# A change to a kernel

A Trainium2 kernel in raw Bass. Each change is traced through the code before it is run; then its result is given, and at the end why.

## The inputs

From the reference program:

~~~python
kernel_name = 'mk_adj_ffn_d1_adj_256_2a23b2'
~~~

The reference program's inputs, by name, type and shape:

~~~text
x: float32 [16, 1024, 256]
adj: int32 [16, 1024, 1024]
L0_gnn_Wq: float32 [256, 256]
L0_gnn_bq: float32 [256]
L0_gnn_Wk: float32 [256, 256]
L0_gnn_bk: float32 [256]
L0_gnn_Wv: float32 [256, 256]
L0_gnn_bv: float32 [256]
L0_gnn_Wo: float32 [256, 256]
L0_gnn_bo: float32 [256]
L0_ffn_W_gat: float32 [256, 16]
L0_ffn_att_src: float32 [4, 4]
L0_ffn_att_dst: float32 [4, 4]
L0_ffn_b_gat: float32 [16]
L0_ffn_ln_gamma: float32 [16]
L0_ffn_ln_beta: float32 [16]
L0_ffn_W1: float32 [4, 256, 512]
L0_ffn_b1: float32 [4, 512]
L0_ffn_W2: float32 [4, 512, 256]
L0_ffn_b2: float32 [4, 256]
L0_ffn_edge_index: int32 [2, 1048576]
~~~

## The kernel

This version passes the check below. Parts that the changes do not touch are left out, as marked.

~~~python
from contextlib import ExitStack
import concourse.bass as bass
from concourse import mybir
P = 128
H, HD = 8, 32
SCALE = HD ** -0.5
LN_EPS = 1e-5
GC = 16
ROW = 32
MASKED = -1.0e30
LEAK = 0.2
NO_KEY = -1.0e29
ALU = mybir.AluOpType
ACT = mybir.ActivationFunctionType
F32, BF16, I32 = mybir.dt.float32, mybir.dt.bfloat16, mybir.dt.int32
AX_X = mybir.AxisListType.X
N, D = 1024, 256
# ... lines 18 to 20 left out
class Chain:
    def __init__(self, engine, sem):
        self.engine, self.sem, self.count = engine, sem, 0
    def __call__(self, ins):
        self.count += 1
        ins.then_inc(self.sem, 1)
        self.engine.wait_ge(self.sem, self.count)
    def restart(self):
        self.engine.sem_clear(self.sem)
        self.count = 0
    def loop(self, times, body):
        with self.engine.Fori(0, times) as i:
            self.restart()
            body(i)
        self.restart()
M = 16 * N
E = 1048576
EC = E // P
LAST = M - 1
KEY_BIT = 0x40000000
NSEG = 16
SEG, SEG_CAP = EC // NSEG, 72
CL_CAP = 144
HC = 8
ROW_CAP = 672
# ... lines 46 to 49 left out
SLOTS = 768
KT = SLOTS // P
FAR = 4194304.0
STAGES = (("segments", 8), ("rows", 2), ("cells", 3), ("buckets", 1), ("slots", 2))
def attention_phase(nc, d, B):
    with ExitStack() as ctx:
        def sb(name, shape, dt=F32):
            return ctx.enter_context(nc.sbuf_tensor(name, shape, dt))
        def sem(name):
            return ctx.enter_context(nc.semaphore(name))
# ... lines 60 to 64 left out
        ident = sb("ident", [P, P])
# ... lines 66 to 70 left out
        xnT = sb("xnT", [P, 2, N])
# ... lines 72 to 76 left out
        x1 = qf[:, :, :].rearrange("p g (t d) -> p (g t) d", d=D)
# ... lines 78 to 93 left out
        tab = sb("tab", [P, TN, ROW])
        tmp16 = kf[:, 0, 0:TN * GC].rearrange("p (t n) -> p t n", t=TN)
        iota8 = sb("iota8", [P, P, HC], BF16)
        cnt = sb("a_cnt", [P, P])
# ... lines 98 to 101 left out
        dummy = sb("a_dummy", [P, 3])
# ... lines 103 to 105 left out
        MERGED = NBSEG * BSEG_CAP + P
        merged, slots = store[:, 0:MERGED], store[:, MERGED:MERGED + SLOTS]
# ... lines 108 to 112 left out
        live, clamped = qf[:, 0, :], qf[:, 1, :]
# ... lines 114 to 117 left out
        ps = ctx.enter_context(nc.psum_tensor("ps", [P, 8, 512], F32))
        A0 = 6
        O0 = 4
        s_w, s_setup, s_ready = sem("s_w"), sem("s_setup"), sem("s_ready")
# ... lines 122 to 124 left out
        s_x, s_rstd, s_xn, s_tr, s_xnT, s_q, s_k, s_v = (sem("s_" + n) for n in ("x", "rstd", "xn", "tr", "xnT", "q", "k", "v"))
# ... lines 126 to 132 left out
        s_st, s_exp, s_pv, s_o, s_dve = sem("s_st"), sem("s_exp"), sem("s_pv"), sem("s_o"), sem("s_dve")
        s_num, s_den = sem("s_num"), sem("s_den")
        s_stage = sem("s_stage")
        s_edges, s_hot, s_counted, s_added = sem("s_edges"), sem("s_hot"), sem("s_counted"), sem("s_added")
        s_wo, s_x1, s_mv, s_xn2, s_tr2, s_xn2T, s_h, s_tab, s_out = (
# ... lines 138 to 141 left out
        block = ctx.enter_context(nc.Block())
        SORTS = [0, 20, 20, 14, 14, 12, 10, 0, 0]
# ... lines 144 to 147 left out
        HALVES = [3, 3, 3, 3, 2, 2, 0, 0]
# ... lines 149 to 160 left out
        def _(sp):
# ... lines 162 to 176 left out
            for stage, first, end in stages():
                with sp.Fori(first, end) as i:
# ... lines 179 to 185 left out
                    for a in range(4):
                        rows = slice(32 * a, 32 * a + 32)
# ... lines 188 to 207 left out
        def _(pool):
            def setup(n, ins):
                ins.then_inc(s_setup, 1)
                pool.wait_ge(s_setup, n)
# ... lines 212 to 227 left out
            def scatter_keys(b):
                times = ROW_CAP // 16 // 3
                with pool.Fori(0, times) as k:
                    at = bass.ds((b * times + k) * 16, 16)
# ... lines 232 to 263 left out
        def _(act):
            act.wait_ge(s_ready, 1)
            act.wait_ge(s_w, 16 * 13)
            for stage, first, end in stages():
                with act.Fori(first, end) as i:
# ... lines 269 to 295 left out
                    for a in range(4):
                        rows = slice(32 * a, 32 * a + 32)
# ... lines 298 to 325 left out
        def _(dve):
# ... lines 327 to 342 left out
            def place_keys():
                note_left(between, kept)
                bi = kp[:, 0, :, :].rearrange("p g n -> p (g n)").bitcast(I32)[:, 0:ROW_CAP]
                same, rank = (kp[:, n, :, :].rearrange("p g n -> p (g n)").bitcast(F32)[:, 0:ROW_CAP] for n in (1, 2))
                bucket, pos = qf[:, 0, 0:ROW_CAP + 1], qf[:, 1, 0:ROW_CAP]
                low = float(KEY_BIT >> 21)
# ... lines 349 to 366 left out
            for stage, first, end in stages():
# ... lines 368 to 371 left out
                with dve.Fori(first, end) as i:
# ... lines 373 to 413 left out
                    def find(values, out, step):
                        at = out[:, 8 * (step // 2):8 * (step // 2) + 8]
                        link(dve.match_replace(values, at, values, 0.0) if step % 2 else dve.max(at, values))
                    def split_destinations(g):
                        at = slice(g * CL_CAP, (g + 1) * CL_CAP)
# ... lines 419 to 437 left out
                    def segment_step(j, n):
# ... lines 439 to 445 left out
                        done, clamp_steps, live_steps = sum(SORTS[:j]), CL_CAP // 4, SEG_CAP // 4
# ... lines 447 to 554 left out
        def _(pe):
            pe.wait_ge(s_ready, 1)
            pe.wait_ge(s_w, 16 * 13)
            for stage, first, end in stages():
                with pe.Fori(first, end) as i:
# ... lines 560 to 625 left out
                    def weighted_values(j, c):
# ... lines 627 to 633 left out
                        for nh in range(2):
                            for r, lhs in enumerate((vt[:, c, 32 * h:32 * h + 32], ones32[:, :])):
                                at = 64 * nh + 32 * r
# ... lines 637 to 669 left out
                    pe.wait_ge(s_exp, H * TN)
# ... lines 671 to 682 left out
                    pe.wait_ge(s_x1, TN)
                    for t in range(TN):
                        for c in range(2):
                            last = pe.matmul(ps[:, 0, t * GC:(t + 1) * GC], xnT[:, c, t * P:(t + 1) * P], wgat[:, c, :],
# ... lines 687 to 737 stand in the diff
                ins.then_inc(s_setup, 1)
                pool.wait_ge(s_setup, n)
            setup(1, pool.iota(iota[:, :], [[1, P]], base=0, channel_multiplier=0, allow_small_or_imprecise_dtypes=True))
            setup(2, pool.memset(ident[:, :], 0.0))
# ... lines 742 to 747 stand in the diff
            with pool.Fori(0, SLOTS // 32) as i:
                for b in range(2):
                    pool.wait_ge(s_copied, i * 2 + b + 1)
                    pool.tensor_copy(sidx[:, b, :], idx_flat[:, bass.ds(i * 32 + b * 16, 16)]).then_inc(s_stage, 1)
                    pool.wait_ge(s_stage, i * 4 + 2 * b + 1)
                    pool.tensor_tensor(dummy[:, 1 + b:2 + b], dummy[:, 0:1], dummy[:, 0:1], ALU.add).then_inc(s_stage, 1)
                    for c in range(16):
                        pool.indirect_dma_start(stage[:, b, c, :], None, table, bass.IndirectOffsetOnAxis(ap=sidx[:, b, c:c + 1], axis=0),
# ... lines 756 to 770 stand in the diff
            pe.wait_ge(s_idx, 2)
            for n, t in enumerate((idx, low)):
# ... lines 773 to 780 stand in the diff
                        pe.wait_ge(s_sd, 2 * k + n - 7)
                    for hd in range(4):
                        last = pe.transpose(ps[:, (2 * k + n) % 8, hd * P:(hd + 1) * P], G[:, k * P:(k + 1) * P, 16 + 4 * n + hd], ident[:, :])
                    last.then_inc(s_back, 1)
            pe.wait_ge(s_w, 1)
            for k in range(KT):
                for n, t in enumerate((s, f)):
                    if 2 * k + n >= 8:
                        pe.wait_ge(s_bk, 2 * k + n - 7)
                    for hd in range(4):
                        last = pe.transpose(ps[:, (2 * k + n) % 8, hd * P:(hd + 1) * P], t[:, hd, k * P:(k + 1) * P], ident[:, :])
                    last.then_inc(s_back, 1)
            pe.wait_ge(s_w, 2)
            sums = ps[:, :, :].rearrange("p b (c n) -> p (b c) n", n=32)
            with pe.Fori(0, P // 2) as i:
                for b in range(2):
                    pe.wait_ge(s_hot, i * 2 + b + 1)
                    for k in range(KT):
                        last = pe.matmul(sums[:, bass.ds(i * 2 + b, 1), 0:24].rearrange("p a n -> p (a n)"), hot[:, b, k, :],
                                         G[:, bass.ds(i * 2 + (b + k * P), 1), :].rearrange("p a n -> p (a n)"), start=k == 0, stop=k == KT - 1)
                    last.then_inc(s_used, 1)
# ... lines 802 to 833 stand in the diff
                    dve.tensor_copy(t[:, :, k * P:(k + 1) * P], ps[:, (2 * k + n) % 8, :].rearrange("p (h b) -> p h b", h=4)).then_inc(s_sd, 1)
            dve.wait_ge(s_sd, 2 * KT)
            link(dve.tensor_tensor(dd[:, :, :], dd[:, :, :], head[:, None, :].to_broadcast([P, 4, SLOTS]), ALU.mult))
            for hd in range(4):
                dve.tensor_tensor_scan(r[:, hd, :], same[:, :], dd[:, hd, :], 0.0, ALU.mult, ALU.add)
# ... lines 839 to 848 left out
            dve.tensor_tensor(s[:, :, :], s[:, :, :], r[:, :, :], ALU.subtract).then_inc(s_pre, 1)
            link(dve.tensor_tensor(f[:, :, :], f[:, :, :], head[:, None, :].to_broadcast([P, 4, SLOTS]), ALU.mult))
            dve.wait_ge(s_exp, 1)
            dve.memset(dummy2[:, 3:4], 0.0).then_inc(s_w, 1)
            for k in range(KT):
                for n in range(2):
                    dve.wait_ge(s_back, 2 * KT + 2 * k + n + 1)
                    dve.tensor_copy(G[:, k * P:(k + 1) * P, 16 + 4 * n:20 + 4 * n],
                                    ps[:, (2 * k + n) % 8, :].rearrange("p (h b) -> p b h", h=4)).then_inc(s_bk, 1)
            dve.wait_ge(s_bk, 2 * KT)
            dve.tensor_tensor(G[:, :, 0:16].rearrange("p t (h e) -> p t h e", h=4), G[:, :, 0:16].rearrange("p t (h e) -> p t h e", h=4),
                              G[:, :, 16:20][:, :, :, None].to_broadcast([P, SLOTS, 4, 4]), ALU.mult).then_inc(s_w, 1)
            with dve.Fori(0, P // 2) as i:
                for b in range(2):
                    dve.wait_ge(s_used, i * 2 + b + 1)
                    dve.tensor_tensor(hot[:, b, :, :], iota[:, None, :].to_broadcast([P, KT, P]),
                                      lowT[:, :, bass.ds(i * 2 + b, 1)].to_broadcast([P, KT, P]), ALU.is_equal).then_inc(s_hot, 1)
# ... lines 866 to 897 left out
def general_phase(nc, d, edges=E):
    with ExitStack() as ctx:
        def sb(name, shape, dt=F32):
            return ctx.enter_context(nc.sbuf_tensor(name, shape, dt))
        def sem(name):
            return ctx.enter_context(nc.semaphore(name))
        over, flag = sb("g_over", [P, 1]), sb("g_flag", [P, 1], I32)
        ident, low = sb("g_ident", [P, P]), sb("g_low", [P, P])
        cnt = sb("g_cnt", [P, P])
        crow = sb("g_crow", [P, ROW])
        rows = sb("g_rows", [P, P, ROW])
# ... lines 909 to 911 left out
        keep, dst = sb("g_keep", [P, 1]), sb("g_dst", [P, 1])
# ... lines 913 to 915 left out
        eq, pen, t1 = sb("g_eq", [P, P]), sb("g_pen", [P, P]), sb("g_t1", [P, P])
# ... lines 917 to 920 left out
        dummy = sb("g_dummy", [P, 8])
        ps = ctx.enter_context(nc.psum_tensor("g_ps", [P, 3, 512], F32))
        s_in, s_setup, s_flag, s_v, s_pre, s_exp, s_init, s_stored = (
            sem("g_s_" + n) for n in ("in", "setup", "flag", "v", "pre", "exp", "init", "stored"))
        s_e, s_next, s_idx, s_g, s_row, s_vv, s_sum, s_new, s_xx, s_yy, s_pool = (
            sem("g_s_" + n) for n in ("e", "next", "idx", "g", "row", "vv", "sum", "new", "xx", "yy", "pool"))
        s_back, s_sums, s_out = sem("g_s_back"), sem("g_s_sums"), sem("g_s_out")
        block = ctx.enter_context(nc.Block())
# ... lines 929 to 935 left out
        def _(sp):
            sp.dma_start(over[:, :], d.over).then_inc(s_in, 16)
            sp.wait_ge(s_flag, 1)
            overflow = sp.value_load(flag[0:1, 0:1], min_val=0, max_val=1)
            with sp.If(overflow > 0):
                sp.dma_start(cnt[:, :], d.cnt).then_inc(s_in, 16)
                sp.dma_start(rows[:, :, :], by_tile(table)).then_inc(s_in, 16)
                sp.dma_start(crow[:, :], table[LAST:LAST + 1, :].to_broadcast([P, ROW])).then_inc(s_in, 16)
                sp.wait_ge(s_init, 1)
                sp.dma_start(by_tile(d.state), state[:, :, :]).then_inc(s_stored, 16)
                with sp.Fori(0, TILES) as i:
                    sp.wait_ge(s_idx, i * 1 + 1)
                    sp.dma_start(esrc[:, :], column(0, i)).then_inc(s_e, 16)
                    sp.dma_start(edst[:, :], column(1, i)).then_inc(s_e, 16)
                sp.wait_ge(s_new, 16 * TILES + 16)
                sp.dma_start(state[:, :, :], by_tile(d.state)).then_inc(s_back, 16)
                sp.wait_ge(s_back, 16)
                sp.dma_start(d.sums, state[:, :, 0:20]).then_inc(s_out, 16)
                sp.wait_ge(s_out, 16)
        @block.gpsimd
        def _(pool):
            def setup(n, ins):
                ins.then_inc(s_setup, 1)
                pool.wait_ge(s_setup, n)
# ... lines 960 to 988 left out
        def _(act):
            act.wait_ge(s_flag, 1)
            overflow = act.value_load(flag[0:1, 0:1], min_val=0, max_val=1)
            with act.If(overflow > 0):
                act.wait_ge(s_pre, 1)
                act.activation(e3[:, :, 0:8], e3[:, :, 0:8], ACT.Exp).then_inc(s_exp, 1)
                with act.Fori(0, TILES) as i:
                    act.wait_ge(s_xx, i * 1 + 1)
                    act.activation(y[:, :], y[:, :], ACT.Exp).then_inc(s_yy, 1)
        @block.tensor
        def _(pe):
            pe.wait_ge(s_flag, 1)
            overflow = pe.value_load(flag[0:1, 0:1], min_val=0, max_val=1)
            with pe.If(overflow > 0):
                pe.wait_ge(s_setup, 5)
                with pe.Fori(0, TILES) as i:
                    pe.wait_ge(s_idx, i * 1 + 2)
                    pe.transpose(ps[:, 0, 0:P], dst[:, 0:1].to_broadcast([P, P]), ident[:, :]).then_inc(s_row, 1)
                    pe.wait_ge(s_g, i * 32 + 32)
                    for hd in range(4):
                        last = pe.transpose(ps[:, 1, hd * P:(hd + 1) * P], g[:, 16 + hd:17 + hd].to_broadcast([P, P]), ident[:, :])
                    last.then_inc(s_row, 1)
                    pe.wait_ge(s_vv, i * 1 + 1)
                    pe.matmul(ps[:, 2, 0:20], eq[:, :], v[:, :], start=True, stop=True).then_inc(s_sum, 1)
        @block.vector
        def _(dve):
            dve.wait_ge(s_flag, 1)
            overflow = dve.value_load(flag[0:1, 0:1], min_val=0, max_val=1)
            with dve.If(overflow > 0):
# ... lines 1018 to 1049 left out
                def tile(i):
# ... lines 1051 to 1057 left out
                    dve.memset(y[:, 0:1], 0.0).then_inc(s_idx, 1)
# ... lines 1059 to 1068 left out
                    dve.wait_ge(s_g, i * 32 + 32)
# ... lines 1070 to 1074 left out
                    dve.tensor_tensor(y[:, :].rearrange("p (a b) -> p a b", a=2), x[:, 0:8].rearrange("p (a b) -> p a b", a=2),
                                      x[:, None, 8:12].to_broadcast([P, 2, 4]), ALU.subtract).then_inc(s_xx, 1)
# ... lines 1077 to 1079 left out
                    dve.tensor_tensor(v[:, 0:16].rearrange("p (h e) -> p h e", h=4), g[:, 0:16].rearrange("p (h e) -> p h e", h=4),
                                      y[:, 0:4, None].to_broadcast([P, 4, 4]), ALU.mult).then_inc(s_vv, 1)
                    link(dve.tensor_tensor(new[:, 0:16].rearrange("p (h e) -> p h e", h=4), old[:, 0:16].rearrange("p (h e) -> p h e", h=4),
                                           y[:, 4:8, None].to_broadcast([P, 4, 4]), ALU.mult))
                    link(dve.tensor_tensor(new[:, 16:20], old[:, 16:20], y[:, 4:8], ALU.mult))
                    link(dve.tensor_copy(new[:, 24:32], old[:, 24:32]))
                    dve.wait_ge(s_sum, i * 1 + 1)
                    link(dve.tensor_tensor(new[:, 0:20], new[:, 0:20], ps[:, 2, 0:20], ALU.add))
# ... lines 1088 to 1108 stand in the diff
        sq = sb("x_sq", [P, P, GC])
        st = sb("x_st", [P, P, 4])
        score = sb("x_score", [P, P, NE])
        sel = sb("x_sel", [P, P, NE])
# ... lines 1113 to 1131 stand in the diff
        def _(sp):
# ... lines 1133 to 1154 stand in the diff
                ins.then_inc(s_setup, 1)
                pool.wait_ge(s_setup, n)
            setup(1, pool.memset(eps[:, :], LN_EPS))
            setup(2, pool.memset(tri[:, :, :], 1.0))
            setup(3, pool.affine_select(out=tri[:, :, :], in_=tri[:, :, :], compare_op=ALU.is_gt, fill=0.0, base=0,
# ... lines 1160 to 1170 stand in the diff
            act.wait_ge(s_var, 1)
# ... lines 1172 to 1222 stand in the diff
            link(dve.reciprocal(st[:, :, :], st[:, :, :]))
            link(dve.tensor_tensor(agg[:, :, :].rearrange("p t (h e) -> p t h e", h=4), sums[:, :, 0:16].rearrange("p t (h e) -> p t h e", h=4),
                                   st[:, :, :, None].to_broadcast([P, P, 4, 4]), ALU.mult))
            link(dve.tensor_tensor(agg[:, :, :], agg[:, :, :], gpar[:, None, 0, :].to_broadcast([P, P, GC]), ALU.add))
            link(dve.tensor_reduce(st[:, :, 0], agg[:, :, :], AX_X, ALU.add))
# ... lines 1228 to 1231 left out
            dve.tensor_scalar(st[:, :, 1], st[:, :, 1], 1.0 / GC, None, ALU.mult).then_inc(s_var, 1)
            dve.wait_ge(s_std, 1)
# ... lines 1234 to 1247 left out
            link(dve.tensor_scalar(sel[:, :, :], sel[:, :, :], 1.5, None, ALU.is_lt))
            link(dve.tensor_reduce(st[:, :, 0], score[:, :, :], AX_X, ALU.max))
            dve.tensor_tensor(gate[:, :, :], score[:, :, :], wide(st[:, :, 0:1], NE), ALU.subtract).then_inc(s_var, 1)
            dve.wait_ge(s_std, 2)
            link(dve.tensor_tensor(gate[:, :, :], gate[:, :, :], sel[:, :, :], ALU.mult))
# ... lines 1253 to 1278 stand in the diff
    d = Arrays()
    d.x, d.adj, d.out, d.edges = a["x"], a["adj"], out, a["L0_ffn_edge_index"]
    d.wqT, d.wkT, d.wvT, d.woT = a["WqT"], a["WkT"], a["WvT"], a["WoT"]
    d.bq, d.bk, d.bv, d.bo = a["L0_gnn_bq"], a["L0_gnn_bk"], a["L0_gnn_bv"], a["L0_gnn_bo"]
    d.wgat, d.att_src, d.att_dst, d.b_gat = a["L0_ffn_W_gat"], a["L0_ffn_att_src"], a["L0_ffn_att_dst"], a["L0_ffn_b_gat"]
    d.gamma, d.beta = a["L0_ffn_ln_gamma"], a["L0_ffn_ln_beta"]
    d.w1, d.b1, d.w2, d.b2 = a["L0_ffn_W1"], a["L0_ffn_b1"], a["L0_ffn_W2"], a["L0_ffn_b2"]
    d.x1 = scratch("x1_scratch", (16, N, D))
    d.xnT = scratch("xnT_scratch", (16, P, 2, N))
    d.tab = scratch("tab_scratch", (16, N, ROW))
    d.cells = scratch("cells_scratch", (P * CELLS, 1))
    d.slots = scratch("slots_scratch", (P, SLOTS))
    d.cnt = scratch("cnt_scratch", (P, P))
# ... lines 1292 to 1298 stand in the diff
    expert_phase(nc, d)
_INS = ["x", "adj", "L0_gnn_bq", "L0_gnn_bk", "L0_gnn_bv", "L0_gnn_bo", "L0_ffn_W_gat", "L0_ffn_att_src", "L0_ffn_att_dst",
        "L0_ffn_b_gat", "L0_ffn_ln_gamma", "L0_ffn_ln_beta", "L0_ffn_W1", "L0_ffn_b1", "L0_ffn_W2", "L0_ffn_b2", "L0_ffn_edge_index"]
_TRANSPOSED = {"WqT": "L0_gnn_Wq", "WkT": "L0_gnn_Wk", "WvT": "L0_gnn_Wv", "WoT": "L0_gnn_Wo"}
# ... lines 1303 to 1318 left out
~~~

## The check

Each version is built for the chip and then run in the instruction-level simulator with its race detector on. The run must end, and the outputs must be finite and agree with the reference within bounds. A version can fail by a data race, a semaphore race, a deadlock, NaN or inf, wrong values, a read of memory that it has not written, or a refusal by the build. The simulator fills memory that was never written with NaN and refuses most reads of bytes that still belong to an earlier tile. The race detector takes semaphore waits and drains, with what follows from them, as order. Queue order serves between TensorE's matmuls and transposes, except in the row-tile case below; on another engine it does not order a compute instruction's write after an earlier compute instruction's read, whatever the distance. It also counts as data races, when nothing orders them, two engines on one PSUM bank and 32-partition quadrant, reads included; two matmuls from different row tiles of one tiling mode into one bank and quadrant; and two Pool instructions in which different Q7 cores both read or both write the same 16 partitions, the cores being counted from each operand's start partition. A wait on an engine's compute instruction covers its earlier compute instructions. Most reads of SBUF or PSUM bytes last written under another tensor's name are refused, padding included.

## Change 1, to the kernel above

~~~diff
--- before.py
+++ after.py
@@ -687,51 +687,143 @@
                                              start=c == 0, stop=c == 1)
                     last.then_inc(s_h, 1)
                     next_batch(pe, i)
+F = 2 * D
+NE = 4
+FT = F // P
+CHUNK = 512
+CT = CHUNK // P
+BODY = 2 * NE
+EARLY = 8
+class Experts:
+    def __init__(self, nc, ctx, name):
+        def sb(n, shape):
+            return ctx.enter_context(nc.sbuf_tensor(name + n, shape, F32))
+        self.w1, self.w2 = sb("w1", [P, NE, 2, F]), sb("w2", [P, NE, FT, D])
+        self.b1, self.b2 = sb("b1", [P, NE, FT]), sb("b2", [P, NE, D])
+        self.xT = sb("xT", [P, 2, 2, CHUNK])
+        self.hid = sb("hid", [P, 2, FT, CHUNK])
+        self.ps = ctx.enter_context(nc.psum_tensor(name + "ps", [P, 8, 512], F32))
+        self.s_w, self.s_up, self.s_act, self.s_down, self.s_y, self.s_used = (
+            ctx.enter_context(nc.semaphore(name + n)) for n in ("s_w", "s_up", "s_act", "s_down", "s_y", "s_used"))
+        self.s_in = [ctx.enter_context(nc.semaphore(name + n)) for n in ("s_in0", "s_in1")]
+        self.LOADED = 16 * (3 + NE * FT)
+    def load(self, sp, d):
+        sp.dma_start(self.w1[:, :, :, :], d.w1.rearrange("e (c p) f -> p e c f", p=P)).then_inc(self.s_w, 16)
+        sp.dma_start(self.w2[:, :, :, :], d.w2.rearrange("e (c p) n -> p e c n", p=P)).then_inc(self.s_w, 16)
+        sp.dma_start(self.b2[:, :, :].rearrange("p e n -> p (e n)"),
+                     d.b2.rearrange("e n -> (e n)").rearrange("(a n) -> a n", a=1).to_broadcast([P, NE * D])).then_inc(self.s_w, 16)
+        for e in range(NE):
+            for f in range(FT):
+                sp.dma_start(self.b1[:, e, f:f + 1], d.b1[e, f * P:(f + 1) * P].rearrange("(p a) -> p a", a=1)).then_inc(self.s_w, 16)
+    def load_nodes(self, sp, graphs, i, h):
+        sp.wait_ge(self.s_used, i * 2 + h + 1)
+        at = slice(i, i + 1) if isinstance(i, int) else bass.ds(i, 1)
+        sp.dma_start(self.xT[:, h, :, :], graphs[at, :, :, h * CHUNK:(h + 1) * CHUNK].rearrange("a p c n -> p (a c) n"))\
+            .then_inc(self.s_in[h], 16)
+    def begin(self, dve, cells):
+        dve.memset(cells[:, 0:1], 0.0).then_inc(self.s_used, 2)
+        dve.memset(cells[:, 1:2], 0.0).then_inc(self.s_y, 2)
+        dve.memset(cells[:, 2:3], 0.0).then_inc(self.s_down, 2)
+        dve.memset(cells[:, 3:4], 0.0).then_inc(self.s_act, 4)
+    def activate(self, act, i, n):
+        act.wait_ge(self.s_down, i * BODY + n + 1)
+        for f in range(FT):
+            act.wait_ge(self.s_up, (i * BODY + n) * FT + f + 1)
+            act.activation(self.hid[:, n % 2, f, :], self.ps[:, f, :], ACT.Gelu, bias=self.b1[:, n % NE, f:f + 1]).then_inc(self.s_act, 1)
+    def up(self, pe, i, n):
+        h, e = n // NE, n % NE
+        if e == 0:
+            pe.wait_ge(self.s_in[h], i * 16 + 16)
+        for f in range(FT):
+            pe.wait_ge(self.s_act, (i * BODY + n) * FT + f + 1)
+            for c in range(2):
+                last = pe.matmul(self.ps[:, f, :], self.w1[:, e, c, f * P:(f + 1) * P], self.xT[:, h, c, :], start=c == 0, stop=c == 1)
+            last.then_inc(self.s_up, 1)
+        if e == NE - 1:
+            pe.sem_inc(self.s_used, 1)
+    def down(self, pe, i, n):
+        e, at = n % NE, 4 + 2 * (n % 2)
+        pe.wait_ge(self.s_act, (i * BODY + n) * FT + FT + 4)
+        pe.wait_ge(self.s_y, i * BODY + n + 1)
+        for t in range(CT):
+            for f in range(FT):
+                last = pe.matmul(self.ps[:, at + t // 2, (t % 2) * D:(t % 2 + 1) * D], self.hid[:, n % 2, f, t * P:(t + 1) * P],
+                                 self.w2[:, e, f, :], start=f == 0, stop=f == FT - 1)
+        last.then_inc(self.s_down, 1)
+    def graph(self, pe, i):
+        self.up(pe, i, 0)
+        for n in range(BODY):
+            if n + 1 < BODY:
+                self.up(pe, i, n + 1)
+            self.down(pe, i, n)
+    def take(self, dve, y, i, n):
+        at = 4 + 2 * (n % 2)
+        dve.wait_ge(self.s_down, i * BODY + n + 3)
+        return dve.tensor_tensor(y, self.ps[:, at:at + 2, :].rearrange("p b (c n) -> p (b c) n", c=2),
+                                 self.b2[:, None, n % NE, :].to_broadcast([P, CT, D]), ALU.add)
 def message_phase(nc, d):
+    with ExitStack() as ctx:
+        class Slots:
+            pass
+        m = Slots()
+        m.head = ctx.enter_context(nc.sbuf_tensor("m_head", [P, SLOTS], F32))
+        m.same = ctx.enter_context(nc.sbuf_tensor("m_same", [P, SLOTS], F32))
+        m.pen = ctx.enter_context(nc.sbuf_tensor("m_pen", [P, 2, SLOTS], F32))
+        m.lowT = ctx.enter_context(nc.sbuf_tensor("m_lowT", [P, KT, P], F32))
+        m.G = ctx.enter_context(nc.sbuf_tensor("m_G", [P, SLOTS, 24], F32))
+        m.iota = ctx.enter_context(nc.sbuf_tensor("m_iota", [P, P], F32))
+        m.ident = ctx.enter_context(nc.sbuf_tensor("m_ident", [P, P], F32))
+        gather_rows(nc, d, m)
+        sum_messages(nc, d, m)
+def gather_rows(nc, d, m):
     with ExitStack() as ctx:
         def sb(name, shape, dt=F32):
             return ctx.enter_context(nc.sbuf_tensor(name, shape, dt))
         def sem(name):
             return ctx.enter_context(nc.semaphore(name))
+        head, same, pen, lowT, G, iota, ident = m.head, m.same, m.pen, m.lowT, m.G, m.iota, m.ident
+        x = Experts(nc, ctx, "early_")
+        y = sb("m_y", [P, 2, CT, D])
         slots = sb("m_slots", [P, SLOTS])
         ki = sb("m_ki", [P, SLOTS], I32)
         dsti = sb("m_dsti", [P, SLOTS], I32)
         live = sb("m_live", [P, SLOTS])
-        head = sb("m_head", [P, SLOTS])
         dst = sb("m_dst", [P, SLOTS + 2])
         low = sb("m_low", [P, SLOTS])
         idx = sb("m_idx", [P, SLOTS])
-        idxT, lowT = sb("m_idxT", [P, KT, P], I32), sb("m_lowT", [P, KT, P])
-        same = sb("m_same", [P, SLOTS])
-        pen = sb("m_pen", [P, 2, SLOTS])
+        idxT = sb("m_idxT", [P, KT, P], I32)
         sidx = sb("m_sidx", [P, 2, 16], I32)
         stage = sb("m_stage", [P, 2, 16, ROW])
-        G = sb("m_G", [P, SLOTS, 24])
-        s, dd = sb("m_s", [P, 4, SLOTS]), sb("m_d", [P, 4, SLOTS])
-        f, r = sb("m_f", [P, 4, SLOTS]), sb("m_r", [P, 4, SLOTS])
-        hot = sb("m_hot", [P, 2, KT, P])
-        iota = sb("m_iota", [P, P])
-        ident = sb("m_ident", [P, P])
-        rows = sb("m_rows", [P, P, ROW])
-        crow = sb("m_crow", [P, ROW])
-        cnt = sb("m_cnt", [P, P])
-        A = sb("m_A", [P, P, 24])
-        dummy, dummy2 = sb("m_dummy", [P, 3]), sb("m_dummy2", [P, 8])
-        ps = ctx.enter_context(nc.psum_tensor("m_ps", [P, 8, 512], F32))
-        s_in, s_setup, s_v, s_idx, s_tr, s_stage = (sem("m_s_" + n) for n in ("in", "setup", "v", "idx", "tr", "stage"))
+        dummy, dummy2, zeros = sb("m_dummy", [P, 3]), sb("m_dummy2", [P, 8]), sb("m_zeros", [P, 8])
+        ps = x.ps
+        s_in, s_setup, s_v, s_idx, s_tr, s_stage, s_copied = (
+            sem("m_s_" + n) for n in ("in", "setup", "v", "idx", "tr", "stage", "copied"))
         s_g = [sem("m_s_g0"), sem("m_s_g1")]
-        s_copied, s_sd, s_back, s_bk, s_hot, s_used, s_sum, s_pre, s_exp, s_w, s_done, s_out = (
-            sem("m_s_" + n) for n in ("copied", "sd", "back", "bk", "hot", "used", "sum", "pre", "exp", "w", "done", "out"))
+        s_stored = [sem("m_s_st0"), sem("m_s_st1")]
         block = ctx.enter_context(nc.Block())
+        HALVES = SLOTS // 16 // EARLY
+        COPY_AFTER = (1, 2, 3, 5, 6, 7)
+        assert len(COPY_AFTER) == HALVES
         @block.sync
         def _(sp):
             sp.dma_start(slots[:, :], d.slots).then_inc(s_in, 16)
-            sp.dma_start(cnt[:, :], d.cnt).then_inc(s_in, 16)
-            sp.dma_start(rows[:, :, :], d.tab.rearrange("b n c -> (b n) c").rearrange("(t p) c -> p t c", p=P)).then_inc(s_in, 16)
-            sp.dma_start(crow[:, :], d.tab.rearrange("b n c -> (b n) c")[LAST:LAST + 1, :].to_broadcast([P, ROW])).then_inc(s_in, 16)
-            sp.wait_ge(s_done, 1)
-            sp.dma_start(d.sums, A[:, :, 0:20]).then_inc(s_out, 16)
-            sp.wait_ge(s_out, 16)
+            x.load(sp, d)
+            sp.wait_ge(s_setup, 5)
+            for b in range(2):
+                sp.dma_start(d.scrap[:, b * 8:b * 8 + 8], zeros[:, :]).then_inc(s_stored[b], 16)
+            for h in range(2):
+                x.load_nodes(sp, d.xnT, 0, h)
+            with sp.Fori(0, EARLY) as i:
+                for h in range(2):
+                    for n in range(h * NE, h * NE + NE):
+                        sp.wait_ge(x.s_y, i * BODY + n + 3)
+                        sp.dma_start(d.early[bass.ds(i, 1), h, :, n % NE, :, :].rearrange("a p t c -> p (a t) c"), y[:, n % 2, :, :])\
+                            .then_inc(s_stored[n % 2], 16)
+                    x.load_nodes(sp, d.xnT, i + 1, h)
+            for h in range(2):
+                sp.wait_ge(x.s_in[h], 16 * (EARLY + 1))
+            for b in range(2):
+                sp.wait_ge(s_stored[b], 16 * (EARLY * NE + 1))
         @block.gpsimd
         def _(pool):
             def setup(n, ins):
@@ -742,6 +834,7 @@
             setup(3, pool.affine_select(out=ident[:, :], in_=ident[:, :], compare_op=ALU.not_equal, fill=1.0, base=0,
                                         pattern=[[-1, P]], channel_multiplier=1))
             setup(4, pool.memset(dummy[:, :], 0.0))
+            setup(5, pool.memset(zeros[:, :], 0.0))
             pool.wait_ge(s_idx, 3)
             table = d.tab.rearrange("b n c -> (b n) c")
             idx_flat = idxT[:, :, :].rearrange("p k b -> p (k b)")
@@ -756,15 +849,15 @@
                                                 bounds_check=LAST, oob_is_err=False).then_inc(s_g[b], 16)
         @block.scalar
         def _(act):
-            with act.Fori(0, SLOTS // 32) as i:
-                for b in range(2):
-                    act.wait_ge(s_g[b], i * 256 + 256)
-                    act.activation(G[:, bass.ds(i * 32 + b * 16, 16), :], stage[:, b, :, 0:24], ACT.Copy).then_inc(s_copied, 1)
-            act.wait_ge(s_pre, 1)
-            act.activation(s[:, :, :], s[:, :, :], ACT.Exp).then_inc(s_exp, 1)
-            act.wait_ge(s_pre, 2)
-            act.activation(A[:, :, 20:24], A[:, :, 20:24], ACT.Exp).then_inc(s_exp, 1)
-            act.activation(rows[:, :, 20:24], rows[:, :, 20:24], ACT.Exp).then_inc(s_exp, 1)
+            act.wait_ge(x.s_w, x.LOADED)
+            with act.Fori(0, EARLY) as i:
+                for n in range(BODY):
+                    x.activate(act, i, n)
+                    if n in COPY_AFTER:
+                        half = COPY_AFTER.index(n)
+                        act.wait_ge(s_g[half % 2], i * (128 * HALVES) + (half // 2 * 256 + 256))
+                        act.activation(G[:, bass.ds(i * (16 * HALVES) + half * 16, 16), :], stage[:, half % 2, :, 0:24], ACT.Copy)\
+                            .then_inc(s_copied, 1)
         @block.tensor
         def _(pe):
             pe.wait_ge(s_setup, 4)
@@ -773,8 +866,80 @@
                 for k in range(KT):
                     last = pe.transpose(ps[:, 2 * n + k // 4, (k % 4) * P:(k % 4 + 1) * P], t[:, k * P:(k + 1) * P], ident[:, :])
                 last.then_inc(s_tr, 1)
-            pe.wait_ge(s_copied, SLOTS // 16 + 2)
             pe.wait_ge(s_idx, 3)
+            pe.wait_ge(x.s_w, x.LOADED)
+            with pe.Fori(0, EARLY) as i:
+                x.graph(pe, i)
+        @block.vector
+        def _(dve):
+            link = Chain(dve, s_v)
+            dve.wait_ge(s_setup, 4)
+            dve.wait_ge(s_in, 16)
+            link(dve.memset(dst[:, :], -2.0))
+            link(dve.tensor_scalar(ki[:, :], slots[:, :].bitcast(I32), LAST, None, ALU.bitwise_and))
+            link(dve.tensor_scalar(head[:, :], ki[:, :], float(LAST), None, ALU.is_equal))
+            link(dve.tensor_scalar(dsti[:, :], slots[:, :].bitcast(I32), 14, LAST, ALU.logical_shift_right, ALU.bitwise_and))
+            link(dve.tensor_scalar(live[:, :], slots[:, :], 0.0, None, ALU.is_gt))
+            link(dve.scalar_tensor_tensor(out=idx[:, :], in0=dsti[:, :], scalar=-float(LAST), in1=head[:, :], op0=ALU.add, op1=ALU.mult))
+            link(dve.tensor_tensor(idx[:, :], idx[:, :], ki[:, :], ALU.add))
+            link(dve.scalar_tensor_tensor(out=dst[:, 1:SLOTS + 1], in0=dsti[:, :], scalar=1.0, in1=live[:, :], op0=ALU.add, op1=ALU.mult))
+            link(dve.tensor_scalar(dst[:, 1:SLOTS + 1], dst[:, 1:SLOTS + 1], 1.0, None, ALU.subtract))
+            link(dve.tensor_scalar(dsti[:, :], dsti[:, :], P - 1, None, ALU.bitwise_and))
+            link(dve.tensor_scalar(low[:, :], live[:, :], -512.0, 512.0, ALU.mult, ALU.add))
+            link(dve.tensor_tensor(low[:, :], low[:, :], dsti[:, :], ALU.add))
+            link(dve.tensor_tensor(same[:, :], dst[:, 1:SLOTS + 1], dst[:, 0:SLOTS], ALU.is_equal))
+            link(dve.tensor_scalar(pen[:, 0, :], same[:, :], 1.0, -MASKED, ALU.subtract, ALU.mult))
+            link(dve.tensor_tensor(pen[:, 1, :], dst[:, 1:SLOTS + 1], dst[:, 2:SLOTS + 2], ALU.is_equal))
+            link(dve.tensor_scalar(pen[:, 1, :], pen[:, 1, :], 1.0, -MASKED, ALU.subtract, ALU.mult))
+            dve.memset(dummy2[:, 0:1], 0.0).then_inc(s_copied, 2)
+            dve.memset(dummy2[:, 1:2], 0.0).then_inc(s_idx, 2)
+            dve.wait_ge(s_tr, 2)
+            psk = ps[:, 0:4, :].rearrange("p (n b) m -> p n (b m)", n=2)
+            link(dve.tensor_copy(idxT[:, :, :].rearrange("p k b -> p (k b)"), psk[:, 0, 0:SLOTS]))
+            link(dve.tensor_copy(lowT[:, :, :].rearrange("p k b -> p (k b)"), psk[:, 1, 0:SLOTS]))
+            dve.memset(dummy2[:, 2:3], 0.0).then_inc(s_idx, 1)
+            x.begin(dve, dummy2[:, 4:8])
+            dve.wait_ge(x.s_w, x.LOADED)
+            with dve.Fori(0, EARLY) as i:
+                for n in range(BODY):
+                    dve.wait_ge(s_stored[n % 2], i * (16 * NE) + (n // 2 * 16 + 16))
+                    x.take(dve, y[:, n % 2, :, :], i, n).then_inc(x.s_y, 1)
+def sum_messages(nc, d, m):
+    with ExitStack() as ctx:
+        def sb(name, shape, dt=F32):
+            return ctx.enter_context(nc.sbuf_tensor(name, shape, dt))
+        def sem(name):
+            return ctx.enter_context(nc.semaphore(name))
+        head, same, pen, lowT, G, iota, ident = m.head, m.same, m.pen, m.lowT, m.G, m.iota, m.ident
+        s, dd = sb("m_s", [P, 4, SLOTS]), sb("m_d", [P, 4, SLOTS])
+        f, r = sb("m_f", [P, 4, SLOTS]), sb("m_r", [P, 4, SLOTS])
+        hot = sb("m_hot", [P, 2, KT, P])
+        rows = sb("m_rows", [P, P, ROW])
+        crow = sb("m_crow", [P, ROW])
+        cnt = sb("m_cnt", [P, P])
+        A = sb("m_A", [P, P, 24])
+        dummy2 = sb("m_dummy3", [P, 8])
+        ps = ctx.enter_context(nc.psum_tensor("m_ps", [P, 8, 512], F32))
+        s_in, s_v, s_sd, s_back, s_bk, s_hot, s_used, s_pre, s_exp, s_w, s_done, s_out = (
+            sem("n_s_" + n) for n in ("in", "v", "sd", "back", "bk", "hot", "used", "pre", "exp", "w", "done", "out"))
+        block = ctx.enter_context(nc.Block())
+        @block.sync
+        def _(sp):
+            sp.dma_start(cnt[:, :], d.cnt).then_inc(s_in, 16)
+            sp.dma_start(rows[:, :, :], d.tab.rearrange("b n c -> (b n) c").rearrange("(t p) c -> p t c", p=P)).then_inc(s_in, 16)
+            sp.dma_start(crow[:, :], d.tab.rearrange("b n c -> (b n) c")[LAST:LAST + 1, :].to_broadcast([P, ROW])).then_inc(s_in, 16)
+            sp.wait_ge(s_done, 1)
+            sp.dma_start(d.sums, A[:, :, 0:20]).then_inc(s_out, 16)
+            sp.wait_ge(s_out, 16)
+        @block.scalar
+        def _(act):
+            act.wait_ge(s_pre, 1)
+            act.activation(s[:, :, :], s[:, :, :], ACT.Exp).then_inc(s_exp, 1)
+            act.wait_ge(s_pre, 2)
+            act.activation(A[:, :, 20:24], A[:, :, 20:24], ACT.Exp).then_inc(s_exp, 1)
+            act.activation(rows[:, :, 20:24], rows[:, :, 20:24], ACT.Exp).then_inc(s_exp, 1)
+        @block.tensor
+        def _(pe):
             for k in range(KT):
                 for n in range(2):
                     if 2 * k + n >= 8:
@@ -802,32 +967,8 @@
         @block.vector
         def _(dve):
             link = Chain(dve, s_v)
-            dve.wait_ge(s_setup, 4)
-            dve.wait_ge(s_in, 64)
-            link(dve.memset(dst[:, :], -2.0))
-            link(dve.tensor_scalar(ki[:, :], slots[:, :].bitcast(I32), LAST, None, ALU.bitwise_and))
-            link(dve.tensor_scalar(head[:, :], ki[:, :], float(LAST), None, ALU.is_equal))
-            link(dve.tensor_scalar(dsti[:, :], slots[:, :].bitcast(I32), 14, LAST, ALU.logical_shift_right, ALU.bitwise_and))
-            link(dve.tensor_scalar(live[:, :], slots[:, :], 0.0, None, ALU.is_gt))
-            link(dve.scalar_tensor_tensor(out=idx[:, :], in0=dsti[:, :], scalar=-float(LAST), in1=head[:, :], op0=ALU.add, op1=ALU.mult))
-            link(dve.tensor_tensor(idx[:, :], idx[:, :], ki[:, :], ALU.add))
-            link(dve.scalar_tensor_tensor(out=dst[:, 1:SLOTS + 1], in0=dsti[:, :], scalar=1.0, in1=live[:, :], op0=ALU.add, op1=ALU.mult))
-            link(dve.tensor_scalar(dst[:, 1:SLOTS + 1], dst[:, 1:SLOTS + 1], 1.0, None, ALU.subtract))
-            link(dve.tensor_scalar(dsti[:, :], dsti[:, :], P - 1, None, ALU.bitwise_and))
-            link(dve.tensor_scalar(low[:, :], live[:, :], -512.0, 512.0, ALU.mult, ALU.add))
-            link(dve.tensor_tensor(low[:, :], low[:, :], dsti[:, :], ALU.add))
-            link(dve.tensor_tensor(same[:, :], dst[:, 1:SLOTS + 1], dst[:, 0:SLOTS], ALU.is_equal))
-            link(dve.tensor_scalar(pen[:, 0, :], same[:, :], 1.0, -MASKED, ALU.subtract, ALU.mult))
-            link(dve.tensor_tensor(pen[:, 1, :], dst[:, 1:SLOTS + 1], dst[:, 2:SLOTS + 2], ALU.is_equal))
-            link(dve.tensor_scalar(pen[:, 1, :], pen[:, 1, :], 1.0, -MASKED, ALU.subtract, ALU.mult))
-            dve.memset(dummy2[:, 0:1], 0.0).then_inc(s_copied, 2)
             dve.memset(dummy2[:, 6:7], 0.0).then_inc(s_used, 2)
-            dve.memset(dummy2[:, 1:2], 0.0).then_inc(s_idx, 2)
-            dve.wait_ge(s_tr, 2)
-            psk = ps[:, 0:4, :].rearrange("p (n b) m -> p n (b m)", n=2)
-            link(dve.tensor_copy(idxT[:, :, :].rearrange("p k b -> p (k b)"), psk[:, 0, 0:SLOTS]))
-            link(dve.tensor_copy(lowT[:, :, :].rearrange("p k b -> p (k b)"), psk[:, 1, 0:SLOTS]))
-            dve.memset(dummy2[:, 2:3], 0.0).then_inc(s_idx, 1)
+            dve.wait_ge(s_in, 48)
             for k in range(KT):
                 for n, t in enumerate((s, dd)):
                     dve.wait_ge(s_back, 2 * k + n + 1)
@@ -1088,21 +1229,13 @@
                     dve.memset(dummy[:, 6:7], 0.0).then_inc(s_next, 1)
                     dve.wait_ge(s_new, i * 16 + 32)
                 link.loop(TILES, tile)
-F = 2 * D
-NE = 4
-FT = F // P
-CHUNK = 512
-CT = CHUNK // P
 def expert_phase(nc, d):
     with ExitStack() as ctx:
         def sb(name, shape, dt=F32):
             return ctx.enter_context(nc.sbuf_tensor(name, shape, dt))
         def sem(name):
             return ctx.enter_context(nc.semaphore(name))
-        w1 = sb("x_w1", [P, NE, 2, F])
-        w2 = sb("x_w2", [P, NE, FT, D])
-        b1 = sb("x_b1", [P, NE, FT])
-        b2 = sb("x_b2", [P, NE, D])
+        x = Experts(nc, ctx, "late_")
         gpar = sb("x_gpar", [P, 3, GC])
         sums = sb("x_sums", [P, P, 20])
         agg = sb("x_agg", [P, P, GC])
@@ -1113,19 +1246,16 @@
         gate = sb("x_gate", [P, P, NE])
         tri = sb("x_tri", [P, NE, NE])
         eps = sb("x_eps", [P, 1])
-        xT = sb("x_xT", [P, 2, 2, CHUNK])
         res = sb("x_res", [P, 2, CT, D])
-        hid = sb("x_hid", [P, 2, FT, CHUNK])
+        early = sb("x_early", [P, 2, NE, CT, D])
+        res2 = sb("x_res2", [P, 2, CT, D])
         y = sb("x_y", [P, 2, CT, D])
         dummy2, zeros = sb("x_dummy2", [P, 8]), sb("x_zeros", [P, 8])
-        ps = ctx.enter_context(nc.psum_tensor("x_ps", [P, 8, 512], F32))
-        s_w, s_setup, s_v, s_std, s_var, s_gate = (sem("x_s_" + n) for n in ("w", "setup", "v", "std", "var", "gate"))
-        s_in = [sem("x_s_in0"), sem("x_s_in1")]
-        s_up, s_act, s_down, s_y, s_fin = (sem("x_s_" + n) for n in ("up", "act", "down", "y", "fin"))
-        s_out = [sem("x_s_out0"), sem("x_s_out1")]
+        s_w, s_setup, s_v, s_std, s_var = (sem("x_s_" + n) for n in ("w", "setup", "v", "std", "var"))
+        s_added, s_fin, s_fin2 = sem("x_s_added"), sem("x_s_fin"), sem("x_s_fin2")
+        s_res, s_out, s_early = ([sem(f"x_s_{n}0"), sem(f"x_s_{n}1")] for n in ("res", "out", "early"))
         block = ctx.enter_context(nc.Block())
-        NW = 7
-        BODY = 2 * NE
+        NW = 4
         def node_rows(t, b, half):
             return t[bass.ds(b, 1), half * CHUNK:(half + 1) * CHUNK, :].rearrange("a (t p) n -> p (a t) n", p=P)
         @block.sync
@@ -1133,22 +1263,17 @@
             sp.dma_start(sums[:, :, :], d.sums).then_inc(s_w, 16)
             for n, t in enumerate((d.b_gat, d.gamma, d.beta)):
                 sp.dma_start(gpar[:, n, :], t.rearrange("(a n) -> a n", a=1).to_broadcast([P, GC])).then_inc(s_w, 16)
-            sp.dma_start(w1[:, :, :, :], d.w1.rearrange("e (c p) f -> p e c f", p=P)).then_inc(s_w, 16)
-            sp.dma_start(w2[:, :, :, :], d.w2.rearrange("e (c p) n -> p e c n", p=P)).then_inc(s_w, 16)
-            sp.dma_start(b2[:, :, :].rearrange("p e n -> p (e n)"),
-                         d.b2.rearrange("e n -> (e n)").rearrange("(a n) -> a n", a=1).to_broadcast([P, NE * D])).then_inc(s_w, 16)
-            for e in range(NE):
-                for f in range(FT):
-                    sp.dma_start(b1[:, e, f:f + 1], d.b1[e, f * P:(f + 1) * P].rearrange("(p a) -> p a", a=1)).then_inc(s_w, 16)
-            with sp.Fori(0, 16) as i:
+            x.load(sp, d)
+            with sp.Fori(0, 16 - EARLY) as i:
                 for h in range(2):
-                    sp.wait_ge(s_fin, i * 2 + h + 1)
-                    sp.dma_start(xT[:, h, :, :], d.xnT[bass.ds(i, 1), :, :, h * CHUNK:(h + 1) * CHUNK].rearrange("a p c n -> p (a c) n"))\
-                        .then_inc(s_in[h], 16)
-                    sp.wait_ge(s_out[h], i * 16 + 16)
-                    sp.dma_start(res[:, h, :, :], node_rows(d.x1, i, h)).then_inc(s_in[h], 16)
-            sp.wait_ge(s_out[0], 16 * 17)
-            sp.wait_ge(s_out[1], 16 * 17)
+                    x.load_nodes(sp, d.xnT[EARLY:, :, :, :], i, h)
+                    sp.wait_ge(s_out[h], i * 32 + 32)
+                    sp.dma_start(res[:, h, :, :], node_rows(d.x1[EARLY:, :, :], i, h)).then_inc(s_res[h], 16)
+                    sp.dma_start(res2[:, h, :, :], node_rows(d.x1, i, h)).then_inc(s_early[h], 16)
+                    sp.dma_start(early[:, h, :, :, :].rearrange("p e t c -> p (e t c)"),
+                                 d.early[bass.ds(i, 1), h, :, :, :, :].rearrange("a p e t c -> p (a e t c)")).then_inc(s_early[h], 16)
+            for h in range(2):
+                sp.wait_ge(s_out[h], 32 * (17 - EARLY))
         @block.gpsimd
         def _(pool):
             def setup(n, ins):
@@ -1160,11 +1285,14 @@
                                         pattern=[[1, NE], [-1, NE]], channel_multiplier=0))
             setup(4, pool.memset(zeros[:, :], 0.0))
             for h in range(2):
-                pool.dma_start(d.scrap[:, h * 8:h * 8 + 8], zeros[:, :]).then_inc(s_out[h], 16)
-            with pool.Fori(0, 16) as i:
+                pool.dma_start(d.scrap[:, h * 16:h * 16 + 8], zeros[:, :]).then_inc(s_out[h], 16)
+                pool.dma_start(d.scrap[:, h * 16 + 8:h * 16 + 16], zeros[:, :]).then_inc(s_out[h], 16)
+            with pool.Fori(0, 16 - EARLY) as i:
                 for h in range(2):
-                    pool.wait_ge(s_fin, i * 2 + h + 3)
-                    pool.dma_start(node_rows(d.out, i, h), res[:, h, :, :]).then_inc(s_out[h], 16)
+                    pool.wait_ge(s_fin, i * 2 + h + 1)
+                    pool.dma_start(node_rows(d.out[EARLY:, :, :], i, h), res[:, h, :, :]).then_inc(s_out[h], 16)
+                    pool.wait_ge(s_fin2, i * 2 + h + 1)
+                    pool.dma_start(node_rows(d.out, i, h), res2[:, h, :, :]).then_inc(s_out[h], 16)
         @block.scalar
         def _(act):
             act.wait_ge(s_setup, 3)
@@ -1172,51 +1300,21 @@
             act.activation(st[:, :, 2], st[:, :, 1], ACT.Sqrt, bias=eps[:, 0:1]).then_inc(s_std, 1)
             act.wait_ge(s_var, 2)
             act.activation(gate[:, :, :], gate[:, :, :], ACT.Exp).then_inc(s_std, 1)
-            act.wait_ge(s_w, 16 * (NW + 16))
-            with act.Fori(0, 16) as i:
+            act.wait_ge(x.s_w, x.LOADED)
+            with act.Fori(0, 16 - EARLY) as i:
                 for n in range(BODY):
-                    e = n % NE
-                    act.wait_ge(s_down, i * BODY + n + 1)
-                    for f in range(FT):
-                        act.wait_ge(s_up, (i * BODY + n) * FT + f + 1)
-                        act.activation(hid[:, n % 2, f, :], ps[:, f, :], ACT.Gelu, bias=b1[:, e, f:f + 1]).then_inc(s_act, 1)
+                    x.activate(act, i, n)
         @block.tensor
         def _(pe):
-            pe.wait_ge(s_w, 16 * (NW + 16))
-            pe.wait_ge(s_gate, 1)
-            def up(i, n):
-                h, e = n // NE, n % NE
-                if e == 0:
-                    pe.wait_ge(s_in[h], i * 32 + 32)
-                for f in range(FT):
-                    pe.wait_ge(s_act, (i * BODY + n) * FT + f + 1)
-                    for c in range(2):
-                        last = pe.matmul(ps[:, f, :], w1[:, e, c, f * P:(f + 1) * P], xT[:, h, c, :], start=c == 0, stop=c == 1)
-                    last.then_inc(s_up, 1)
-            def down(i, n):
-                e, at = n % NE, 4 + 2 * (n % 2)
-                pe.wait_ge(s_act, (i * BODY + n) * FT + FT + 4)
-                pe.wait_ge(s_y, i * BODY + n + 1)
-                for t in range(CT):
-                    for f in range(FT):
-                        last = pe.matmul(ps[:, at + t // 2, (t % 2) * D:(t % 2 + 1) * D], hid[:, n % 2, f, t * P:(t + 1) * P], w2[:, e, f, :],
-                                         start=f == 0, stop=f == FT - 1)
-                last.then_inc(s_down, 1)
-            with pe.Fori(0, 16) as i:
-                up(i, 0)
-                for n in range(BODY):
-                    if n + 1 < BODY:
-                        up(i, n + 1)
-                    down(i, n)
+            pe.wait_ge(x.s_w, x.LOADED)
+            with pe.Fori(0, 16 - EARLY) as i:
+                x.graph(pe, i)
         @block.vector
         def _(dve):
             link = Chain(dve, s_v)
             dve.wait_ge(s_setup, 3)
-            dve.memset(dummy2[:, 0:1], 0.0).then_inc(s_fin, 2)
-            dve.memset(dummy2[:, 1:2], 0.0).then_inc(s_y, 2)
-            dve.memset(dummy2[:, 2:3], 0.0).then_inc(s_down, 2)
-            dve.memset(dummy2[:, 3:4], 0.0).then_inc(s_act, 4)
-            dve.wait_ge(s_w, 16 * (NW + 16))
+            x.begin(dve, dummy2[:, 4:8])
+            dve.wait_ge(s_w, 16 * NW)
             def wide(x, n):
                 return x.to_broadcast([P, P, n])
             link(dve.tensor_scalar(st[:, :, :], sums[:, :, 16:20], 1e-16, None, ALU.add))
@@ -1253,26 +1351,34 @@
             link(dve.tensor_reduce(st[:, :, 0], gate[:, :, :], AX_X, ALU.add))
             link(dve.reciprocal(st[:, :, 0], st[:, :, 0]))
             link(dve.tensor_tensor(gate[:, :, :], gate[:, :, :], wide(st[:, :, 0:1], NE), ALU.mult))
-            dve.memset(dummy2[:, 4:5], 0.0).then_inc(s_gate, 1)
+            dve.wait_ge(x.s_w, x.LOADED)
             def combine(i):
                 for n in range(BODY):
-                    h, e, at = n // NE, n % NE, 4 + 2 * (n % 2)
+                    h, e = n // NE, n % NE
                     if e == 0:
-                        dve.wait_ge(s_in[h], i * 32 + 32)
-                    dve.wait_ge(s_down, i * BODY + n + 3)
-                    ins = dve.tensor_tensor(y[:, n % 2, :, :], ps[:, at:at + 2, :].rearrange("p b (c n) -> p (b c) n", c=2),
-                                            b2[:, None, e, :].to_broadcast([P, CT, D]), ALU.add)
-                    ins.then_inc(s_y, 1)
-                    dve.wait_ge(s_y, i * BODY + n + 3)
+                        dve.wait_ge(s_res[h], i * 16 + 16)
+                    ins = x.take(dve, y[:, n % 2, :, :], i, n)
+                    ins.then_inc(x.s_y, 1)
+                    dve.wait_ge(x.s_y, i * BODY + n + 3)
                     for t in range(CT):
                         last = dve.scalar_tensor_tensor(out=res[:, h, t, :], in0=y[:, n % 2, t, :],
-                                                        scalar=gate[:, bass.ds(i * 8 + (h * CT + t), 1), e],
+                                                        scalar=gate[:, bass.ds(i * 8 + (EARLY * 8 + h * CT + t), 1), e],
                                                         in1=res[:, h, t, :], op0=ALU.mult, op1=ALU.add)
                     if e == NE - 1:
                         last.then_inc(s_fin, 1)
                     else:
                         link(last)
-            link.loop(16, combine)
+                    if e == 0:
+                        dve.wait_ge(s_early[h], i * 32 + 32)
+                    for t in range(CT):
+                        last = dve.scalar_tensor_tensor(out=res2[:, h, t, :], in0=early[:, h, e, t, :],
+                                                        scalar=gate[:, bass.ds(i * 8 + (h * CT + t), 1), e],
+                                                        in1=res2[:, h, t, :], op0=ALU.mult, op1=ALU.add)
+                    if e == NE - 1:
+                        last.then_inc(s_fin2, 1)
+                    else:
+                        link(last)
+            link.loop(16 - EARLY, combine)
 def build(nc, a, out):
     def scratch(name, shape, dt=F32):
         return nc.dram_tensor(name, shape, dt, kind="Internal").ap()
@@ -1292,7 +1398,8 @@
     d.over = scratch("over_scratch", (P, 1))
     d.sums = scratch("sums_scratch", (P, P, 20))
     d.state = scratch("state_scratch", (M, ROW))
-    d.scrap = scratch("scrap_scratch", (P, 16))
+    d.early = scratch("early_scratch", (EARLY, 2, P, NE, CT, D))
+    d.scrap = scratch("scrap_scratch", (P, 32))
     attention_phase(nc, d, 16)
     message_phase(nc, d)
     general_phase(nc, d)
~~~

### Trace

1. The hunks, in order.
- Hunk 1 adds class `Experts` (`w1`, `w2`, `b1`, `b2`, `xT`, `hid`, an 8-bank `ps`; `s_w`, `s_up`, `s_act`, `s_down`, `s_y`, `s_used`, `s_in[2]`), with a new `pe.sem_inc(self.s_used, 1)`. It splits `message_phase` into `gather_rows` and `sum_messages`, adds `y`, `zeros`, `s_stored`, and an SP loop storing to `d.early`.
- Hunk 2: `setup(5, pool.memset(zeros...))`.
- Hunk 3: ACT interleaves Gelu with the `stage` to `G` copies.
- Hunk 4: PE runs `x.graph` for 8 graphs; DVE set-up moves; `sum_messages` gets its own block and `m_ps`.
- Hunk 5: DVE of `sum_messages` waits `s_in` 48.
- Hunks 6 to 11: `expert_phase` uses `Experts`, 8 trips, `early`, `res2`, `s_res`, `s_early`, `s_fin2`; `s_gate` is removed.
- Last hunk: `d.early`, and `d.scrap` widened to 32.

2. SBUF in `gather_rows`, bytes per partition. Shared: head 3072, same 3072, pen 6144, lowT 3072, G 73728, iota 512, ident 512 = 90112. Experts: w1 16384, w2 16384, b1 64, b2 4096, xT 8192, hid 16384 = 61504. Local: y 8192; slots, ki, dsti, live, low, idx, idxT 7×3072 = 21504; dst 3080; sidx 128; stage 4096; dummies 76; together 37076. Total 188692, about 184 KiB against about 208 usable. `sum_messages`: 90112 + 49152 + 6144 + 16384 + 128 + 512 + 12288 + 32 = 174752. `expert_phase` gains early 32768 and res2 8192 on roughly 113 KB. All fit. PSUM: `early_ps` is released with its ExitStack before `m_ps` takes the 8 banks.

3. `LOADED = 16 * (3 + 16) = 304`; `load` issues 3 + 16 DMAs. PE, ACT and DVE wait for the full count, so that count is unambiguous.

4. PSUM hand-over. The set-up transposes write banks 0 to 3; DVE copies them through `link` and then raises `s_idx` to 3. PE has `pe.wait_ge(s_idx, 3)` before `x.graph`, which orders the first `up` matmul after both copies.

5. Up, activate, down. With the seed 4, `up` for unit u, bank f waits `s_act >= 4u+f+1`, which is the Gelu of unit u−1 on bank f. `down` waits `4u+8`, all four Gelus of u. `activate` waits `s_down >= u+1`; seed 2 means `down(u−2)`, the last reader of `hid[:, n % 2]`. `take` waits `u+3`, that is `down(u)`. Seeds come from `begin` before any counted increment can occur, because `up` waits on `s_act` 1. In `down`, two groups share a bank but run one after the other, so no group is open when the next `start` clears bits. This chain holds.

6. `y` in `gather_rows`. SP waits `x.s_y >= u+3`, the `take` of u. DVE waits `s_stored[n%2] >= i*64 + (n//2)*16 + 16`: u=0 needs 16 (scrap store), u=2 needs 32, i=7, n=7 needs 512. The next store on that semaphore needs the `take` that follows this wait, so one DMA is in flight per semaphore. Final total 16×33 = 528 matches `16 * (EARLY * NE + 1)`.

7. The `G` copies. 8 trips × 6 = 48 = 768/16. Trip i, half 0 waits `s_g[0] >= 768i+256`; half 5 waits `s_g[1] >= 768i+768`; the last is 6144 = 24×256. Pool's `s_copied >= i*2+b+1` with seed 2 holds the next gather until the copy two back completes. Columns `96i+16*half` reach 767. Consistent.

8. `xT` reloading: who writes, who reads, what orders them? The writer is `load_nodes`: `sp.wait_ge(self.s_used, i * 2 + h + 1)`, then the DMA into `xT[:, h]`. Readers are the `up` matmuls with moving operand `self.xT[:, h, c, :]`. Seed 2 admits the first two loads (needs 1 and 2). Every later count comes from `pe.sem_inc(self.s_used, 1)` after `up` of n=3 and n=7. Load (1, 0) needs 3, the first `sem_inc`; load (1, 1) needs 4. The counts match. The increment, however, is not attached to a matmul: it is a standalone semaphore operation on the PE queue. The Trainium skill, "PSUM — Partial Sum Buffer", states that semaphore operations run on the sequencer, which only waits for earlier instructions to be dispatched, so such an increment can fire while the matmul is in flight and is no completion signal. No drain and no PE wait on `s_up` stands between the last matmul and the `sem_inc`. So `s_used` alone does not order the DMA write after the reads.

9. Does another wait close it in `gather_rows`? In trip i, before `load_nodes(i+1, h)`, SP has passed `sp.wait_ge(x.s_y, i*BODY + n + 3)` for n = 4h+3. That is `take(u)`, which waited on `down(u)`; its increment rides on a matmul later than all of `up(u)`, and a wait on it covers them. The write is therefore ordered here, through i=7, whose extra load of graph 8 ends `s_in[h]` at 144 = `16 * (EARLY + 1)`.

10. Does another wait close it in `expert_phase`? SP order per (i, h): `load_nodes`, then `sp.wait_ge(s_out[h], i*32+32)`, then three DMAs. The old guard `sp.wait_ge(s_fin, ...)` is gone. Before `load_nodes(1, 0)`, SP has waited on `s_used >= 1, 2`, `s_out[0] >= 32` and `s_out[1] >= 32`. Both are met by the two scrap DMAs, which carry no PE history. Then `s_used >= 3` passes on the bare `sem_inc`. PE waits executed before that `sem_inc`: the last is `s_act >= 3*4+3+1 = 16`, the Gelu of unit 2, f=3, which covers `up(2)` only. The eight matmuls of `up(0, 3)` read `xT[:, 0]` and are covered by nothing. The `s_out[0] >= 64` wait, which would cover them through `s_fin`, comes after the DMA. The DMA of graph 9 into `xT[:, 0]` thus has no order against those reads. The same happens for (1, 1): SP has seen `s_out[0] >= 64`, which reaches `down(0,3)` but not `up(0,7)`. This recurs on every trip to i=7.

11. Could `s_used` raise a semaphore fault first? The seed of 2 precedes the first `sem_inc` through the `s_act` seed, issued later by DVE. A second `sem_inc` before SP's wait only follows the first on one queue. No ambiguous wait is seen. Whether the builder accepts `pe.sem_inc` is not shown; `sem_clear` appears in `Chain`, which says little about it.

12. The rest of `expert_phase`. `s_out[h]`: scrap gives 32; trip i needs 32i+32, both stores of trip i−1; later stores need `res` reloaded after that wait. Final 32×9 = 288 matches. `s_res` 16i+16 and `s_early` 32i+32 are full counts. `gate` rows run 64+8i.. to 127 and 8i.. to 63. `y` reuse: the `res` operations reading `y` are linked, or covered by a later link before `take(n+2)`. Removing `s_gate` leaves PE on `s_act`, seeded by `begin`. `d.early` is fully written, 8×2×4 stores, and drained before its block ends; `sum_messages` relies on that block boundary for `G`, and `s_in` 48 equals three DMAs.

13. Weighing. Space, counts and indices close. The one open fault is step 10: the SP DMA into `late_xT` against the last `up` matmuls, joined only by a sequencer increment. The missing order is structural and arises at trip 1 of `expert_phase`. The doubt is whether the simulator treats `sem_inc` as covering earlier PE work. The forecast is a data race on `xT`.

Verdict before the run: it fails with a data race (chance of passing: 20 in 100).

### Result

The version failed with a data race.

~~~text
RaceCondition: Single-core race (core 0)
WRITE(late_xT) without proper synchronization with prior op READ(late_xT) which is PE instruction #20651, but this WRITE is only synchronized with PE instructions through #20628. The current op is SDMA packets on HWDGE queue of SP (qSPDynamicHW) engines 0,1,2,3,4,5,6,7,8,9,10,11,12,13,14,15 (#737 on engine 0).
Prior Instruction I-15901 :  PE Matmult wait:S[late_s_act]>=R[PE_tmp_15898] out=[dt.float32@late_ps_set+1536:[[4096, 128], [1, 512]]] in=[dt.float32@late_xT_set:[[2048, 128], [1, 512]], dt.float32@late_w1_set+3456:[[4096, 128], [1, 128]]] start_tensor_calc=True stop_tensor_calc=False tile_size=(128, 128) tile_position=(0, 0) 
Current Instruction I-15475 :  SP DMACopy out=[dt.float32@late_xT_set:[[2048, 128], [512, 2], [1, 512]], R64[SP_bcreg0_lo:SP_bcreg0_hi]] in=[dt.float32@xnT_scratch_set:R[SP_tmp_15473][[1024, 256], [1, 1], [1, 512]], R64[SP_bcreg0_lo:SP_bcreg0_hi]] queue=qSPDynamicHW mode=Copy oob_is_err=True cce_op=AluOpType.bypass single_packet=False ant_dge_precooked=False  update:S[late_s_in0]+=16
~~~

## Trying a fix

Step 10 found this fault: PE #20651 is an `up` read of `late_xT`, while the SP write is ordered only through #20628. `pe.sem_inc(self.s_used, 1)` must first wait for the `s_up` increments of that unit's matmuls; in `Experts.up` one wait serves both phases.

~~~diff
--- before.py
+++ after.py
@@ -741,4 +741,5 @@
             last.then_inc(self.s_up, 1)
         if e == NE - 1:
+            pe.wait_ge(self.s_up, (i * BODY + n) * FT + FT)
             pe.sem_inc(self.s_used, 1)
     def down(self, pe, i, n):
~~~

After unit u the PE has issued exactly 4u+4 increments of `s_up`, each riding on the last matmul of a bank, so the new wait covers every read of `xT[:, h]` before `s_used` rises. Later `s_up` increments follow this wait, and those matmuls need nothing behind it, so no deadlock appears. The largest count is 256. Space is unchanged. The remaining risk is a second fault in the reworked `combine` or its stores, which the race hid. Chance of passing: 85 in 100.

The patched version passed the check.

The run confirms that a PE wait on `s_up` before `sem_inc` orders the reload, and that no second fault was hidden; the patched version was not run on a chip. The patch cures the fault. Twice per graph PE holds back the following `down` until its own `up` has completed, in `gather_rows` too, where step 9 shows that the reload was already ordered. SP's wait in `load_nodes` is another place to mend.

## Why change 1 failed

The rule comes from the Trainium skill, "PSUM — Partial Sum Buffer": a semaphore operation runs on the sequencer, which waits only for earlier instructions to be dispatched, so it signals no completion.

The passing kernel guarded this DMA with `sp.wait_ge(s_fin, i * 2 + h + 1)`, whose increments came from DVE work that followed `down`.

By that page a chip is exposed too: the reload may overwrite `xT` under unfinished matmuls (not run).

The trace in hindsight. The forecast was right. Steps 8 and 10 decided it and hold: step 8 showed that `pe.sem_inc` is no completion signal, and step 10 found no other SP wait that covers the last `up` before the reload in `expert_phase`.

The result settles two doubts: the builder accepts `pe.sem_inc` (step 11), and the detector does not count it as covering earlier matmuls (step 13). Step 12 rested on unprinted builder behaviour for the block boundary ordering `G`. The second race named, at (1, 1), has the same cause; the patched version closes it by waiting for `s_up` 32 after `up` of n=7 in trip 0.

To carry over. When a change frees a buffer for a reloading DMA with a new semaphore, check that the increment rides on the last instruction that reads the buffer or on a later compute instruction of that engine, or follows a drain or a wait that covers that instruction. A standalone `sem_inc` with neither before it is safe only if another wait before the DMA covers the reads. Where the helper has several callers, list the waits before the DMA in each, since one caller's waits may hide the gap.
